# Reordered start-up, earlier split of the folded tail weights, and a residual split shared between two engines in the final tail

A Trainium2 kernel in raw Bass, reviewed for correctness before it was run.

## The reference

~~~python
import numpy as np
import jax
import jax.numpy as jnp
def _softmax(x, axis=-1):
    return jax.nn.softmax(x, axis=axis)
def _gelu(x):
    return jax.nn.gelu(x, approximate=True)
def _silu(x):
    return jax.nn.silu(x)
def _sigmoid(x):
    return jax.nn.sigmoid(x)
def _layernorm(x, axis=-1, eps=1e-05):
    m = jnp.mean(x, axis=axis, keepdims=True)
    v = jnp.var(x, axis=axis, keepdims=True)
    return (x - m) / jnp.sqrt(v + eps)
def _scatter_add(tgt, idx, src, axis=0):
    return tgt.at[idx].add(src)
def _segment_sum(src, seg, n):
    return jax.ops.segment_sum(src, seg, n)
kernel_name = 'mk_cond_resid_d4_seqx_r4_a94a6c'
def setup_inputs(seed: int=0):
    np.random.seed(seed)
    _w = jnp.asarray
    def _rec_inputs():
        import jax
        import jax.numpy as jnp
        _rk = jax.random.key(seed)
        x = 7.22e-05 + 1 * jax.random.normal(jax.random.fold_in(_rk, 1), (4, 512, 256), jnp.float32)
        _lenS = 512 - jax.random.randint(jax.random.fold_in(_rk, 7), (4,), 0, max(1, 512 // 4) + 1, jnp.int32)
        _lenS2 = 512 - jax.random.randint(jax.random.fold_in(_rk, 8), (4,), 0, max(1, 512 // 4) + 1, jnp.int32)
        cond_8 = -0.104238 + 1.01173 * jax.random.normal(jax.random.fold_in(_rk, 11), (4, 8), jnp.float32)
        return (x, cond_8)
    x, cond_8 = _rec_inputs()
    def _L0_cond_setup():
        import jax, jax.numpy as jnp
        import numpy as np
        TOP_K = 2
        NUM_MOE_LAYERS = 12
        def _gemma_mlp(x, gate_w, up_w, down_w):
            g = jnp.einsum('bsh,hi->bsi', x, gate_w)
            u = jnp.einsum('bsh,hi->bsi', x, up_w)
            return jnp.einsum('bsi,ih->bsh', jax.nn.gelu(g, approximate=True) * u, down_w)
        key = jax.random.key(seed)
        ks = jax.random.split(key, 8)
        B, S, H, I, E = (32, 64, 256, 1024, 8)
        std = 0.02
        return {'x': jax.random.normal(ks[0], (B, S, H), jnp.float32), 'router_logits': jax.random.normal(ks[1], (B, E), jnp.float32), 'skill_gate': jax.random.normal(ks[2], (E, H, I), jnp.float32) * std, 'skill_up': jax.random.normal(ks[3], (E, H, I), jnp.float32) * std, 'skill_down': jax.random.normal(ks[4], (E, I, H), jnp.float32) * std, 'shared_gate': jax.random.normal(ks[5], (H, I), jnp.float32) * std, 'shared_up': jax.random.normal(ks[6], (H, I), jnp.float32) * std, 'shared_down': jax.random.normal(ks[7], (I, H), jnp.float32) * std}
    _L0_cond_all = _L0_cond_setup()
    _L0_cond_in = {k: v for k, v in _L0_cond_all.items() if k in ('skill_gate', 'skill_up', 'skill_down', 'shared_gate', 'shared_up', 'shared_down')}
    del _L0_cond_all
    def _L1_cond_setup():
        import jax, jax.numpy as jnp
        import numpy as np
        B, S, D = (16, 512, 256)
        E, H = (8, 512)
        key = jax.random.key(seed)
        ks = jax.random.split(key, 8)
        scale = 0.02
        x = jax.random.normal(ks[0], (B, S, D), dtype=jnp.float32)
        opcode_onehot = jax.random.uniform(ks[1], (B, E), dtype=jnp.float32)
        W_up = jax.random.normal(ks[2], (E, H, D), dtype=jnp.float32) * scale
        b_up = jnp.zeros((E, H), dtype=jnp.float32)
        W_gate = jax.random.normal(ks[3], (E, H, D), dtype=jnp.float32) * scale
        b_gate = jnp.zeros((E, H), dtype=jnp.float32)
        W_down = jax.random.normal(ks[4], (E, D, H), dtype=jnp.float32) * scale
        b_down = jnp.zeros((E, D), dtype=jnp.float32)
        return {'x': x, 'opcode_onehot': opcode_onehot, 'W_up': W_up, 'b_up': b_up, 'W_gate': W_gate, 'b_gate': b_gate, 'W_down': W_down, 'b_down': b_down}
    _L1_cond_all = _L1_cond_setup()
    _L1_cond_in = {k: v for k, v in _L1_cond_all.items() if k in ('W_up', 'b_up', 'W_gate', 'b_gate', 'W_down', 'b_down')}
    del _L1_cond_all
    def _L2_cond_setup():
        import jax, jax.numpy as jnp
        import numpy as np
        key = jax.random.key(seed)
        k1, k2, k3, k4, k5 = jax.random.split(key, 5)
        B, N, T, O, G = (32, 64, 256, 256, 8)
        x = jax.random.normal(k1, (B, N, T), dtype=jnp.float32)
        y = jax.random.uniform(k2, (B, G), dtype=jnp.float32)
        weight = jax.random.normal(k3, (G, O, T), dtype=jnp.float32) * (1.0 / np.sqrt(T))
        mask = jax.random.uniform(k4, (O, T), dtype=jnp.float32)
        bias = jax.random.normal(k5, (O,), dtype=jnp.float32)
        return {'x': x, 'y': y, 'weight': weight, 'mask': mask, 'bias': bias}
    _L2_cond_all = _L2_cond_setup()
    _L2_cond_in = {k: v for k, v in _L2_cond_all.items() if k in ('weight', 'mask', 'bias')}
    del _L2_cond_all
    def _L3_cond_setup():
        import jax, jax.numpy as jnp
        import numpy as np
        R = 16
        ALPHA = 32.0
        SCALING = ALPHA / R
        key = jax.random.key(seed)
        ks = jax.random.split(key, 6)
        B, T, C, O, E = (16, 375, 256, 256, 8)
        x = jax.random.normal(ks[0], (B, T, C), dtype=jnp.float32)
        w = jax.random.uniform(ks[1], (B, E), dtype=jnp.float32)
        W_base = jax.random.normal(ks[2], (O, C), dtype=jnp.float32) * 0.02
        b_base = jax.random.normal(ks[3], (O,), dtype=jnp.float32) * 0.02
        As = jax.random.normal(ks[4], (E, R, C), dtype=jnp.float32) * 0.02
        Bs = jax.random.normal(ks[5], (E, O, R), dtype=jnp.float32) * 0.02
        return {'x': x, 'w': w, 'W_base': W_base, 'b_base': b_base, 'As': As, 'Bs': Bs}
    _L3_cond_all = _L3_cond_setup()
    _L3_cond_in = {k: v for k, v in _L3_cond_all.items() if k in ('W_base', 'b_base', 'As', 'Bs')}
    del _L3_cond_all
    return {'x': x, 'cond_8': cond_8, 'L0_cond_skill_gate': _L0_cond_in['skill_gate'], 'L0_cond_skill_up': _L0_cond_in['skill_up'], 'L0_cond_skill_down': _L0_cond_in['skill_down'], 'L0_cond_shared_gate': _L0_cond_in['shared_gate'], 'L0_cond_shared_up': _L0_cond_in['shared_up'], 'L0_cond_shared_down': _L0_cond_in['shared_down'], 'L1_cond_W_up': _L1_cond_in['W_up'], 'L1_cond_b_up': _L1_cond_in['b_up'], 'L1_cond_W_gate': _L1_cond_in['W_gate'], 'L1_cond_b_gate': _L1_cond_in['b_gate'], 'L1_cond_W_down': _L1_cond_in['W_down'], 'L1_cond_b_down': _L1_cond_in['b_down'], 'L2_cond_weight': _L2_cond_in['weight'], 'L2_cond_mask': _L2_cond_in['mask'], 'L2_cond_bias': _L2_cond_in['bias'], 'L3_cond_W_base': _L3_cond_in['W_base'], 'L3_cond_b_base': _L3_cond_in['b_base'], 'L3_cond_As': _L3_cond_in['As'], 'L3_cond_Bs': _L3_cond_in['Bs']}
def reference(x, cond_8, L0_cond_skill_gate, L0_cond_skill_up, L0_cond_skill_down, L0_cond_shared_gate, L0_cond_shared_up, L0_cond_shared_down, L1_cond_W_up, L1_cond_b_up, L1_cond_W_gate, L1_cond_b_gate, L1_cond_W_down, L1_cond_b_down, L2_cond_weight, L2_cond_mask, L2_cond_bias, L3_cond_W_base, L3_cond_b_base, L3_cond_As, L3_cond_Bs):
    import jax
    import jax.numpy as jnp
    def _L0_cond_ref(x, router_logits, skill_gate, skill_up, skill_down, shared_gate, shared_up, shared_down):
        import jax, jax.numpy as jnp
        import numpy as np
        TOP_K = 2
        NUM_MOE_LAYERS = 12
        def _gemma_mlp(x, gate_w, up_w, down_w):
            g = jnp.einsum('bsh,hi->bsi', x, gate_w)
            u = jnp.einsum('bsh,hi->bsi', x, up_w)
            return jnp.einsum('bsi,ih->bsh', jax.nn.gelu(g, approximate=True) * u, down_w)
        B = x.shape[0]
        E = skill_gate.shape[0]
        rw = jax.nn.softmax(router_logits.astype(jnp.float32), axis=-1)
        w, sel = jax.lax.top_k(rw, TOP_K)
        w = w / w.sum(axis=-1, keepdims=True)
        w = w.astype(x.dtype)
        scale = 1.0 / NUM_MOE_LAYERS
        w = scale * w + (1.0 - scale) * jax.lax.stop_gradient(w)
        dense_w = jnp.zeros((B, E), x.dtype).at[jnp.arange(B)[:, None], sel].add(w)
        def step(acc, params):
            g, u, d, we = params
            return (acc + we[:, None, None] * _gemma_mlp(x, g, u, d), None)
        out, _ = jax.lax.scan(step, jnp.zeros_like(x), (skill_gate, skill_up, skill_down, dense_w.T))
        out = out + _gemma_mlp(x, shared_gate, shared_up, shared_down)
        return out
    def _L1_cond_ref(x, opcode_onehot, W_up, b_up, W_gate, b_gate, W_down, b_down):
        import jax, jax.numpy as jnp
        import numpy as np
        B, S, D = (16, 512, 256)
        E, H = (8, 512)
        expert = jnp.argmax(opcode_onehot, axis=-1)
        wu, bu = (W_up[expert], b_up[expert])
        wg, bg = (W_gate[expert], b_gate[expert])
        wd, bd = (W_down[expert], b_down[expert])
        up = jnp.einsum('bsd,bhd->bsh', x, wu) + bu[:, None, :]
        gate = jnp.einsum('bsd,bhd->bsh', x, wg) + bg[:, None, :]
        hidden = jax.nn.silu(up) * gate
        out = jnp.einsum('bsh,bdh->bsd', hidden, wd) + bd[:, None, :]
        return out
    def _L2_cond_ref(x, y, weight, mask, bias):
        import jax, jax.numpy as jnp
        import numpy as np
        masked_w = weight * mask[None, :, :]
        w_bot = jnp.einsum('bg,got->bot', y, masked_w)
        return jnp.einsum('bnt,bot->bno', x, w_bot) + bias
    def _L3_cond_ref(x, w, W_base, b_base, As, Bs):
        import jax, jax.numpy as jnp
        import numpy as np
        R = 16
        ALPHA = 32.0
        SCALING = ALPHA / R
        out = jnp.einsum('btc,oc->bto', x, W_base) + b_base
        h = jnp.einsum('btc,erc->bter', x, As)
        lora = jnp.einsum('bter,eor,be->bto', h, Bs, w)
        return out + lora * SCALING
    x = x + _L0_cond_ref(x, cond_8, L0_cond_skill_gate, L0_cond_skill_up, L0_cond_skill_down, L0_cond_shared_gate, L0_cond_shared_up, L0_cond_shared_down)
    x = x + _L1_cond_ref(x, cond_8, L1_cond_W_up, L1_cond_b_up, L1_cond_W_gate, L1_cond_b_gate, L1_cond_W_down, L1_cond_b_down)
    x = x + _L2_cond_ref(x, cond_8, L2_cond_weight, L2_cond_mask, L2_cond_bias)
    x = x + _L3_cond_ref(x, cond_8, L3_cond_W_base, L3_cond_b_base, L3_cond_As, L3_cond_Bs)
    return x
_drawn_inputs = setup_inputs
def setup_inputs(seed=0):
    import zlib
    import numpy as np
    out = dict(_drawn_inputs(seed))
    spreads = {'L1_cond_b_up': (0.0, 0.8), 'L1_cond_b_gate': (0.0, 0.8), 'L1_cond_b_down': (0.0, 0.1)}
    factors = {'L3_cond_b_base': 6.989}
    for name, (base, spread) in spreads.items():
        noise = np.random.default_rng([zlib.crc32(name.encode()), seed]).standard_normal(out[name].shape)
        drawn = base * np.exp(spread * noise) if base else spread * noise
        out[name] = jnp.asarray(drawn.astype(out[name].dtype))
    for name, factor in factors.items():
        out[name] = (out[name] * factor).astype(out[name].dtype)
    return out
~~~

## The kernel before

This version passed the check below.

Parts that the change does not touch are left out, as marked.

~~~python
import numpy as np
import concourse.bass as bass
from concourse import mybir
from contextlib import ExitStack
F32 = mybir.dt.float32
F32R = mybir.dt.float32r
I32 = mybir.dt.int32
U32 = mybir.dt.uint32
ALU = mybir.AluOpType
ACT = mybir.ActivationFunctionType
AX = mybir.AxisListType
P = 128
B, S, D = 4, 512, 256
E = 8
I0 = 1024
H1 = 512
R = 16
KD = D // P
NQ = S // P
MLP_CHUNKS = I0 // P
CH = 3 * MLP_CHUNKS
C1 = H1 // P
PIECES = CH // 2
RAW_SLOTS = 3
W_SLOTS = 4
KIND = 2 * 3
SCALE = 1.0 / 12
LORA_SCALE = 32.0 / R
PICK = 5 + E
HALF = S // 2
PREP_AT = {1: ("route",), 2: ("x", 1), 3: ("x", 2), 4: ("x", 3), 5: ("turn",), 8: ("bias",), 9: ("rows",)}
PREPS = [("x", 0)] + [PREP_AT[i] for i in sorted(PREP_AT)]
L1_AFTER = 5
X2_AT = L1_AFTER + 1
OUT_AT = 8
C_AT = 11
A_FROM = 9
A_SPLIT_AT = A_FROM + E + 2
CA_AT = CH - 1
CA_SPLIT_AT = 1
XSUM_AT = 22
TURN_AT = 17
SPLIT_AHEAD = 2
WARM = (7, 6)
def first(b):
    return isinstance(b, int) and b == 0
def pairs_before(b):
    return 0 if first(b) else b * (CH + 2 * C1) - C1
def hiddens_before(b):
    return 0 if first(b) else b * (CH + C1) - C1
def splits_done(b, i):
    return b * (CH - 2) + i + 1
def tails_before(b):
    return b * 3 - 1 + len(PREPS) if not first(b) else len(PREPS)
def schedule(tail):
# ... lines 56 to 66 left out
SCHED = {False: schedule(False), True: schedule(True)}
ORDER = {later: list(SCHED[later][0]) for later in SCHED}
def hidden_of(b, i):
    return SCHED[not first(b)][1]["L0", i]
def pair_of(b, what, i):
    return SCHED[not first(b)][0][what, i]
ROUTE_STEPS = 13
A_STEPS = E + 3
def product_of(b, what):
    return ("out", "c", "ca").index(what) + 1 - first(b)
def half_slot(m):
    return slice(None), (m % 4) // 2, slice((m % 2) * HALF, (m % 2 + 1) * HALF)
def last_of_slot(m):
    return m - 3 if m >= 4 else m // 2 - 1
def raw_slot(p):
    return (p - 1) % RAW_SLOTS if p else RAW_SLOTS - 1
def raw_uses(b, p):
# ... lines 84 to 86 left out
def build(nc, t):
    ctx = ExitStack()
    with ctx:
        def sb(name, shape, dt=F32):
            return ctx.enter_context(nc.sbuf_tensor(name, shape, dt))
        def sem(name):
            return ctx.enter_context(nc.semaphore(name))
# ... lines 94 to 161 left out
        wpart = sb("wpart", [B, 2])
        warm = hid[:, 0, 0:P]
        pick_diag = sb("pick_diag", [B, B, PICK])
        picks = sb("picks", [P, B, PICK])
        chosen = sb("chosen", [1, B * 3], I32)
        cond_t = sb("cond_t", [E, B])
        y_lora = sb("y_lora", [P, B])
        bias1_raw = sb("bias1_raw", [P, 2 * C1 + KD])
        bias1 = sb("bias1", [P, 2 * C1 + KD])
        mine = sb("mine", [P, PICK])
        bank_a = [ctx.enter_context(nc.psum_tensor(f"bank_a{n}", [P, S], F32)) for n in range(2)]
        bank_b = [ctx.enter_context(nc.psum_tensor(f"bank_b{n}", [P, S], F32)) for n in range(2)]
        out0 = ctx.enter_context(nc.psum_tensor("out0", [P, KD, S], F32))
        tail = ctx.enter_context(nc.psum_tensor("tail", [P, KD, S], F32))
        raw_in = [sem(f"raw_in{s}") for s in range(RAW_SLOTS)]
        first_in = [sem(f"first_in{c}") for c in range(2)]
        x0_in = [sem(f"x0_in{k}") for k in range(KD)]
        x_in = [None] + [sem(f"x_in{b}") for b in range(1, B)]
        cond_in = sem("cond_in")
# ... lines 181 to 211 left out
        a2_step = sem("a2_step")
        weights_f = sem("weights_f")
        weights_hi = sem("weights_hi")
        weights_lo = sem("weights_lo")
        bias1_staged = sem("bias1_staged")
        mine_staged = sem("mine_staged")
        out_ready = sem("out_ready")
        warm_ready = sem("warm_ready")
        x0_turned = sem("x0_turned")
        bank0_done = sem("bank0_done")
        end_hi = sem("end_hi")
        end_f = sem("end_f")
        end_lo = sem("end_lo")
        end_rows = sem("end_rows")
        block = ctx.enter_context(nc.Block())
        def wait(eng, semaphore, value):
            if not (isinstance(value, int) and value <= 0):
                eng.wait_ge(semaphore, value)
        def batch_cols(b):
            return bass.ds(b * S, S)
        def split_slots(i):
            if i < 2:
# ... lines 234 to 237 left out
        def _(sp):
            def load_piece(p, after, gate, up, down):
                s, c = raw_slot(p), (2 * p) % MLP_CHUNKS
                if after is not None:
                    sp.wait_ge(split_lo, after)
                cols = slice(c * P, (c + 2) * P)
                for n, w in ((0, gate), (2, up)):
# ... lines 245 to 261 left out
            for c in range(2):
                cols = slice(c * P, (c + 1) * P)
                for n, w in ((0, shared[0]), (2, shared[1])):
                    sp.dma_start(raw[:, raw_slot(0), n:n + 2, cols],
                                 w.rearrange("(k p) i -> p k i", p=P)[:, :, cols]).then_inc(first_in[c], 16)
                sp.dma_start(raw[:, raw_slot(0), 4:6, cols], shared[2][cols, :].rearrange("p (j d) -> p j d", j=KD))\
                  .then_inc(first_in[c], 16)
            load_piece(1, None, *shared)
            load_piece(2, None, *shared)
# ... lines 271 to 288 left out
        def _(pool):
# ... lines 290 to 310 left out
            pool.dma_start(mask_nat[:, :].rearrange("p (k d) -> p k d", k=KD),
                           t["L2_cond_mask"].rearrange("(k p) d -> p k d", p=P)).then_inc(w2_in, 16)
            pool.wait_ge(tail_ready, PREPS.index(("x", B - 1)) + 1)
            for k in range(KD):
                pool.dma_start(w2_raw[:, :, k * D:(k + 1) * D],
# ... lines 316 to 331 left out
            pool.wait_ge(chosen_ready, 1)
            pool.wait_ge(tail_free, len(PREPS))
            load_l1(0)
            with pool.Fori(1, B) as b:
# ... lines 336 to 342 left out
        def _(act):
            def split(b, i):
                p = i // 2
                if i < 2:
                    act.wait_ge(first_in[i], 48)
                else:
                    act.wait_ge(raw_in[raw_slot(p)], 64 * raw_uses(b, p))
                if i >= 2:
                    if i - W_SLOTS >= 2:
                        wait(act, down_done, hiddens_before(b) + hidden_of(b, i - W_SLOTS) + 1)
                    elif not first(b):
                        last = max(c for c in range(CH) if c >= 2 and (c - i) % W_SLOTS == 0)
                        act.wait_ge(down_done, hiddens_before(b) - CH + last + 1)
                nc.scalar.activation(split_slots(i)[0], raw[:, raw_slot(p), :, (i % 2) * P:(i % 2 + 1) * P],
                                     ACT.Copy).then_inc(split_hi, 1)
            def activate(b, n, pair, func, bias=None):
                act.wait_ge(a_ready, pairs_before(b) + pair + 1)
                wait(act, hid_lo_ready, hiddens_before(b) + n - 1)
                kw = {} if bias is None else {"bias": bias}
                nc.scalar.activation(hid[:, n % 2], bank_a[pair % 2][:, :], func, **kw).then_inc(act_ready, 1)
            def hidden_hi(b, n):
                act.wait_ge(hid_ready, hiddens_before(b) + n + 1)
                wait(act, down_done, hiddens_before(b) + n - 1)
                nc.scalar.activation(hid_hi[:, n % 2], hid[:, n % 2], ACT.Copy).then_inc(hid_hi_ready, 1)
            def prep_hi(what):
                if what[0] == "x":
                    for k in range(KD):
                        if what[1] == 0 and k == 0:
                            act.wait_ge(x0_turned, 1)
                        else:
                            act.wait_ge(tail_ready, PREPS.index(what) + 1)
                        nc.scalar.activation(x_hi[:, k, batch_cols(what[1])], tail[:, k, :], ACT.Copy)\
                            .then_inc(x_hi_ready, 1)
                if what[0] == "bias":
                    act.wait_ge(l3_in, 48)
                    nc.scalar.activation(a3_hi[:, :], a3, ACT.Copy).then_inc(l3_hi, 1)
                    act.wait_ge(tail_free, PREPS.index(("turn",)) + 1)
                    nc.scalar.activation(b3_y_hi[:, :], b3_y, ACT.Copy).then_inc(l3_hi, 1)
            def turn_chunk_hi(b, c):
                pair = pair_of(b, "turn", c)
                flat = w1_hi[:, c].rearrange("p n m -> p (n m)")
                act.wait_ge(b_ready, pairs_before(b) + pair + 1)
                nc.scalar.activation(flat[:, 0:4 * P], bank_a[pair % 2][:, :], ACT.Copy).then_inc(turn_hi, 1)
                nc.scalar.activation(flat[:, 4 * P:6 * P], bank_b[pair % 2][:, 0:2 * P], ACT.Copy).then_inc(turn_hi, 1)
            def l1_chunks(b, n0, pair0):
                for c in range(C1):
                    if c == 0:
                        act.wait_ge(bias1_staged, b)
                    activate(b, n0 + c, pair0 + c, ACT.Silu, bias1[:, c:c + 1])
                    hidden_hi(b, n0 + c)
            def weights_split_hi(hi, whole, ready):
                act.wait_ge(*ready)
                nc.scalar.activation(hi[:, :], whole, ACT.Copy).then_inc(weights_hi, 1)
            def residual_hi(b, stage):
                for k in range(KD):
                    act.wait_ge(xs_ready, 4 * (b - 1) + 2 * stage + k + 1)
                    nc.scalar.activation(xs_hi[:, k], xs[:, k], ACT.Copy).then_inc(xs_hi_ready, 1)
            def last_l1():
                act.wait_ge(bias1_staged, B)
                for m in range(2 * C1):
                    slot = half_slot(m)
                    act.wait_ge(a_ready, pairs_before(B) + m + 1)
                    act.wait_ge(hid_lo_ready, hiddens_before(B) + last_of_slot(m))
                    nc.scalar.activation(hid[slot], bank_a[m % 2][:, 0:HALF], ACT.Silu,
                                         bias=bias1[:, m % C1:m % C1 + 1]).then_inc(act_ready, 1)
                    act.wait_ge(hid_ready, hiddens_before(B) + m + 1)
                    act.wait_ge(down_done, hiddens_before(B) + last_of_slot(m))
                    nc.scalar.activation(hid_hi[slot], hid[slot], ACT.Copy).then_inc(hid_hi_ready, 1)
                    if m == CA_SPLIT_AT:
                        weights_split_hi(ca_hi, tail[:, 1, :], (tail_ready, tails_before(B)))
            def batch(b, with_tail):
                for i in range(CH):
                    n, pair = hidden_of(b, i), pair_of(b, "L0", i)
                    activate(b, n, pair, ACT.Gelu_apprx_tanh)
                    if i + SPLIT_AHEAD < CH:
                        split(b, i + SPLIT_AHEAD)
                    hidden_hi(b, n)
                    if first(b) and i in PREP_AT:
                        prep_hi(PREP_AT[i])
                    if with_tail:
                        if i == 0:
                            residual_hi(b, 0)
                        if i == CA_SPLIT_AT:
                            weights_split_hi(ca_hi, tail[:, 1, :], (tail_ready, tails_before(b)))
                        if i == L1_AFTER:
                            l1_chunks(b, n + 1, pair + 1)
                        if i == X2_AT:
                            residual_hi(b, 1)
                    if i == C_AT:
                        weights_split_hi(c3_hi, c3[:, :], (weights_f, b + 1))
                    if i == A_SPLIT_AT:
                        weights_split_hi(a2_hi, a2[:, :], (a2_step, A_STEPS * (b + 1)))
                    if TURN_AT <= i < TURN_AT + C1:
                        turn_chunk_hi(b, i - TURN_AT)
            act.wait_ge(route_step, 3)
            nc.scalar.activation(expo[:, :], logits[:, :], ACT.Exp, bias=neg_max[:, :],
                                 accum_out=zsum[:, :]).then_inc(exp_done, 1)
            split(0, 0)
            prep_hi(("x", 0))
            split(0, 1)
            batch(0, False)
            with act.Fori(1, B) as b:
                batch(b, True)
            last_l1()
        @block.vector
        def _(dve):
            def split(b, i):
                dve.wait_ge(split_hi, splits_done(b, i))
                hi, lo = split_slots(i)
                nc.vector.tensor_tensor(lo, raw[:, raw_slot(i // 2), :, (i % 2) * P:(i % 2 + 1) * P],
                                        hi.bitcast(F32), ALU.subtract).then_inc(split_lo, 1)
            def hidden(b, n, pair, weight=None, bias=None):
                dve.wait_ge(act_ready, hiddens_before(b) + n + 1)
                dve.wait_ge(b_ready, pairs_before(b) + pair + 1)
                tile, bank = hid[:, n % 2], bank_b[pair % 2][:, :]
# ... lines 458 to 464 left out
            def hidden_lo(b, n):
                dve.wait_ge(hid_hi_ready, hiddens_before(b) + n + 1)
                nc.vector.tensor_tensor(hid_lo[:, n % 2], hid[:, n % 2], hid_hi[:, n % 2].bitcast(F32),
                                        ALU.subtract).then_inc(hid_lo_ready, 1)
            def turn_chunk_lo(b, c):
                pair = pair_of(b, "turn", c)
# ... lines 471 to 474 left out
                nc.vector.tensor_tensor(lo[:, 4 * P:6 * P], bank_b[pair % 2][:, 0:2 * P],
                                        hi[:, 4 * P:6 * P].bitcast(F32), ALU.subtract).then_inc(turn_lo, 1)
            def l1_chunks(b, n0, pair0):
                for c in range(C1):
# ... lines 479 to 482 left out
            def stage_bias1(b):
                dve.wait_ge(w1_in, 96 * b)
                nc.vector.tensor_copy(bias1[:, :], bias1_raw[:, :]).then_inc(bias1_staged, 1)
            def stage_mine(b):
                nc.vector.tensor_copy(mine[:, :], picks[:, bass.ds(b, 1)].rearrange("p a c -> p (a c)"))\
# ... lines 488 to 507 left out
            def c3_sum(b):
                dve.wait_ge(tail_ready, tails_before(b) + product_of(b, "c"))
                nc.vector.tensor_tensor(c3[:, :], tail[:, 0, :], base_t[:, :, :].rearrange("p k d -> p (k d)"), ALU.add)\
                    .then_inc(weights_f, 1)
            def weights_split_lo(b, n, hi, lo, whole):
                dve.wait_ge(weights_hi, 3 * b + n)
                nc.vector.tensor_tensor(lo[:, :], whole, hi[:, :].bitcast(F32), ALU.subtract).then_inc(weights_lo, 1)
            def residual_lo(b, stage):
                for k in range(KD):
                    dve.wait_ge(xs_hi_ready, 4 * (b - 1) + 2 * stage + k + 1)
                    nc.vector.tensor_tensor(xs_lo[:, k], xs[:, k], xs_hi[:, k].bitcast(F32), ALU.subtract)\
                        .then_inc(xs_lo_ready, 1)
            def x_sum(b):
                for k in range(KD):
                    cols = batch_cols(b)
                    nc.vector.tensor_tensor(xs[:, k], x_lo[:, k, cols].bitcast(F32), x_hi[:, k, cols].bitcast(F32),
                                            ALU.add).then_inc(xsum_ready, 1)
            def x1(b):
                dve.wait_ge(down_done, hiddens_before(b))
                dve.wait_ge(xsum_ready, 2 * b)
                for k in range(KD):
                    nc.vector.tensor_tensor(xs[:, k], out0[:, k, :], xs[:, k], ALU.add).then_inc(xs_ready, 1)
                residual_lo(b, 0)
            def x2(b, n_last):
                dve.wait_ge(down_done, hiddens_before(b) + n_last + 1)
                for k in range(KD):
                    nc.vector.scalar_tensor_tensor(xs[:, k], tail[:, k, :], bias1[:, 2 * C1 + k:2 * C1 + k + 1],
                                                   xs[:, k], ALU.add, ALU.add).then_inc(xs_ready, 1)
                residual_lo(b, 1)
            def output_rows(b, q, tiles, sums):
                row = bias_all[:, bass.ds(b - 1, 1)].broadcast_to([P, tiles, D])
                nc.vector.tensor_tensor(out_sb[:, q:q + tiles], sums.rearrange("p (q d) -> p q d", q=tiles), row,
                                        ALU.add).then_inc(out_ready, 1)
            def output(b):
                dve.wait_ge(tail_ready, tails_before(b) + product_of(b, "out"))
                dve.wait_ge(rows_moved, 16 * b)
                for h in range(2):
                    output_rows(b, 2 * h, 2, tail[:, h, :])
            def end_residual(stage, h, products, done):
                cols, n = slice(h * HALF, (h + 1) * HALF), 2 * KD * stage + KD * h
                def add(out, k):
                    if stage == 0:
                        return nc.vector.tensor_tensor(out, products[:, k, cols], xs[:, k, cols], ALU.add)
                    return nc.vector.scalar_tensor_tensor(out, products[:, k, cols], bias1[:, 2 * C1 + k:2 * C1 + k + 1],
                                                          xs[:, k, cols], ALU.add, ALU.add)
                for k in range(KD):
                    dve.wait_ge(*done[k])
                    add(xs_hi[:, k, cols], k).then_inc(end_hi, 1)
                for k in range(KD):
                    add(xs[:, k, cols], k).then_inc(end_f, 1)
                dve.wait_ge(end_hi, n + KD)
                for k in range(KD):
                    dve.wait_ge(end_f, n + k + 1)
                    nc.vector.tensor_tensor(xs_lo[:, k, cols], xs[:, k, cols], xs_hi[:, k, cols].bitcast(F32),
                                            ALU.subtract).then_inc(end_lo, 1)
            def last_tail():
                for m in range(2 * C1):
                    slot, c = half_slot(m), m % C1
                    dve.wait_ge(act_ready, hiddens_before(B) + m + 1)
                    dve.wait_ge(b_ready, pairs_before(B) + m + 1)
                    nc.vector.scalar_tensor_tensor(hid[slot], bank_b[m % 2][:, 0:HALF], bias1[:, C1 + c:C1 + c + 1],
                                                   hid[slot], ALU.add, ALU.mult).then_inc(hid_ready, 1)
                    dve.wait_ge(hid_hi_ready, hiddens_before(B) + m + 1)
                    nc.vector.tensor_tensor(hid_lo[slot], hid[slot], hid_hi[slot].bitcast(F32), ALU.subtract)\
                        .then_inc(hid_lo_ready, 1)
                    if m == 0:
                        end_residual(0, 1, out0, ((down_done, hiddens_before(B)),) * 2)
                    if m == CA_SPLIT_AT:
                        weights_split_lo(B, 0, ca_hi, ca_lo, tail[:, 1, :])
                    if m == C1 + 1:
                        end_residual(1, 0, tail, ((down_done, hiddens_before(B) + C1),) * 2)
                end_residual(1, 1, out0, ((bank0_done, 2), (down_done, hiddens_before(B) + 2 * C1)))
                dve.wait_ge(rows_moved, 16 * B)
                for n, (q, tiles, sums) in enumerate(((0, 2, bank_a[0][:, :]), (2, 1, bank_a[1][:, 0:D]),
                                                      (3, 1, bank_b[1][:, 0:D]))):
                    dve.wait_ge(end_rows, n + 1)
                    output_rows(B, q, tiles, sums)
            steps = [0]
            def chain(ins):
                steps[0] += 1
                ins.then_inc(prep_step, 1)
                dve.wait_ge(prep_step, steps[0])
            def prep(what):
                use = PREPS.index(what)
                if what[0] != "x":
                    dve.wait_ge(tail_ready, use + 1)
                if what[0] == "x":
                    for k in range(KD):
                        cols = batch_cols(what[1])
                        dve.wait_ge(x_hi_ready, 2 * what[1] + k + 1)
                        ins = nc.vector.tensor_tensor(x_lo[:, k, cols], tail[:, k, :], x_hi[:, k, cols].bitcast(F32),
                                                      ALU.subtract)
# ... lines 600 to 625 left out
                else:
# ... lines 627 to 633 left out
                    ins = nc.vector.tensor_tensor(b3_y_lo[:, :], b3_y, b3_y_hi[:, :].bitcast(F32), ALU.subtract)
                ins.then_inc(tail_free, 1)
            route_steps = [0]
            def step(ins):
# ... lines 638 to 640 left out
            def route_maximum():
# ... lines 642 to 644 left out
                step(nc.vector.tensor_scalar(neg_max[:, :], top_l[:, 0:1], -1.0, None, ALU.mult))
            def route_shares():
                dve.wait_ge(exp_done, 1)
                step(nc.vector.reciprocal(zrec[:, :], zsum[:, :]))
# ... lines 649 to 664 left out
            def batch(b, with_tail):
                for i in range(CH):
                    n, pair = hidden_of(b, i), pair_of(b, "L0", i)
                    if i == MLP_CHUNKS:
                        dve.wait_ge(mine_staged, b + 1)
                    m = i // MLP_CHUNKS
                    hidden(b, n, pair, weight=mine[:, m - 1:m] if m else None)
                    if i + SPLIT_AHEAD < CH:
                        split(b, i + SPLIT_AHEAD)
                    hidden_lo(b, n)
                    if first(b) and i in PREP_AT:
                        prep(PREP_AT[i])
                    if with_tail:
                        if i == 0:
                            x1(b)
                            stage_mine(b)
                            stage_bias1(b)
                        if i == CA_SPLIT_AT:
                            weights_split_lo(b, 0, ca_hi, ca_lo, tail[:, 1, :])
                        if i == L1_AFTER:
                            l1_chunks(b, n + 1, pair + 1)
                        if i == X2_AT:
                            x2(b, hidden_of(b, L1_AFTER) + C1)
                        if i == OUT_AT:
                            output(b)
                    if i == C_AT:
                        c3_sum(b)
                        weights_split_lo(b, 1, c3_hi, c3_lo, c3[:, :])
                    if A_FROM <= i <= A_FROM + E + 1:
                        a2_steps(b, i)
                    if i == A_SPLIT_AT:
                        weights_split_lo(b, 2, a2_hi, a2_lo, a2[:, :])
                    if TURN_AT <= i < TURN_AT + C1:
                        turn_chunk_lo(b, i - TURN_AT)
                    if i == XSUM_AT:
                        x_sum(b)
            nc.vector.memset(warm, 0.0).then_inc(warm_ready, 1)
            nc.vector.memset(ones[:, :], 1.0).then_inc(const_dve, 1)
            route_maximum()
            split(0, 0)
            prep(("x", 0))
            split(0, 1)
            route_shares()
            batch(0, False)
            with dve.Fori(1, B) as b:
                batch(b, True)
            stage_bias1(B)
            dve.wait_ge(xsum_ready, 2 * B)
            end_residual(0, 0, out0, ((bank0_done, 1), (down_done, hiddens_before(B))))
            dve.wait_ge(bias1_staged, B)
            last_tail()
        @block.tensor
        def _(pe):
# ... lines 718 to 728 left out
            def down(b, n, weights, banks, start, stop):
                hi, lo = weights
                pe.wait_ge(hid_hi_ready, hiddens_before(b) + n + 1)
                for j in range(KD):
                    nc.tensor.matmul(banks[:, j, :], hi[:, 4 + j], hid_hi[:, n % 2], start=start, stop=False)
                    nc.tensor.matmul(banks[:, j, :], lo[:, 4 + j], hid_hi[:, n % 2], start=False, stop=False)
                pe.wait_ge(hid_lo_ready, hiddens_before(b) + n + 1)
                for j in range(KD):
                    ins = nc.tensor.matmul(banks[:, j, :], hi[:, 4 + j], hid_lo[:, n % 2], start=False, stop=stop)
                ins.then_inc(down_done, 1)
            def turn_chunk(b, c):
                pair = pair_of(b, "turn", c)
# ... lines 741 to 752 left out
            def wait_pair_free(b, pair):
                if pair >= 2:
                    what, i = ORDER[not first(b)][pair - 2]
                    if what == "turn":
                        pe.wait_ge(turn_lo, C1 * b + i + 1)
                    else:
                        pe.wait_ge(hid_ready, hiddens_before(b) + SCHED[not first(b)][1][what, i] + 1)
                elif not first(b):
                    pe.wait_ge(hid_ready, hiddens_before(b) - 1 + pair)
            def first_gate_up():
                (hi, lo), cols = split_slots(0), slice(0, S)
                banks = ((bank_a[0][:, :], 0), (bank_b[0][:, :], 2))
                pe.wait_ge(split_hi, 1)
                for k in range(KD):
                    pe.wait_ge(x_hi_ready, k + 1)
                    for bank, n in banks:
                        nc.tensor.matmul(bank, hi[:, n + k], x_hi[:, k, cols], start=k == 0, stop=False)
                pe.wait_ge(split_lo, 1)
                for bank, n in banks:
                    for k in range(KD):
                        nc.tensor.matmul(bank, lo[:, n + k], x_hi[:, k, cols], start=False, stop=False)
                pe.wait_ge(tail_free, 1)
                for (bank, n), done in zip(banks, (a_ready, b_ready)):
                    for k in range(KD):
                        ins = nc.tensor.matmul(bank, hi[:, n + k], x_lo[:, k, cols], start=False, stop=k == KD - 1)
                    ins.then_inc(done, 1)
            def l0_gate_up(b, i):
                if first(b) and i == 0:
                    return first_gate_up()
                if i >= 2 or first(b):
                    pe.wait_ge(split_lo, splits_done(b, i))
                gate_up(b, pair_of(b, "L0", i), split_slots(i),
                        lambda k: x_hi[:, k, batch_cols(b)], lambda k: x_lo[:, k, batch_cols(b)])
# ... lines 786 to 791 left out
            def last_down_banks():
                hi, lo = split_slots(CH - 1)
                tile = (hiddens_before(B) - 1) % 2
                pe.wait_ge(hid_lo_ready, hiddens_before(B))
                for j, done in ((0, bank0_done), (1, down_done)):
                    product(out0[:, j, :], hi[:, 4 + j], lo[:, 4 + j], hid_hi[:, tile], hid_lo[:, tile], False, True)\
# ... lines 798 to 807 left out
            def c_product(b):
                if first(b):
                    pe.wait_ge(tail_free, len(PREPS))
                else:
                    pe.wait_ge(out_ready, 2 * b)
                for k in range(KD):
                    rows, cols = slice(k * P, (k + 1) * P), bass.ds(b * D, D)
                    ins = product(tail[:, 0, k * D:(k + 1) * D], a3_hi[:, rows], a3_lo[:, rows],
                                  b3_y_hi[:, cols], b3_y_lo[:, cols], True, True)
                ins.then_inc(tail_ready, 1)
            def ca_product(b):
                pe.wait_ge(weights_lo, 3 * b + 2)
                for j in range(KD):
                    for k in range(KD):
                        rows = slice(k * D + j * P, k * D + (j + 1) * P)
                        cols = slice(k * D, (k + 1) * D)
                        ins = product(tail[:, 1, j * D:(j + 1) * D], a2_hi[:, rows], a2_lo[:, rows],
                                      c3_hi[:, cols], c3_lo[:, cols], k == 0, k == KD - 1)
                ins.then_inc(tail_ready, 1)
            def x4_tiles(tiles, bank_of):
                for q in tiles:
# ... lines 829 to 834 left out
            def x4(b):
                pe.wait_ge(xs_lo_ready, 4 * (b - 1) + 4)
                x4_tiles(range(NQ), lambda q: tail[:, q // 2, (q % 2) * D:(q % 2 + 1) * D]).then_inc(tail_ready, 1)
            def last_tail():
                def first_halves():
                    items = ((0, 0), (0, 2), (1, 0), (1, 2))
                    place = lambda m, n: (bank_b if n else bank_a)[m][:, 0:HALF]
                    for k in range(KD):
                        pe.wait_ge(end_hi, k + 1)
                        for m, n in items:
                            if k == 0 and n == 0:
                                pe.wait_ge(hid_ready, hiddens_before(B) + m - 1)
                            nc.tensor.matmul(place(m, n), w1_hi[:, m, n + k], xs_hi[:, k, 0:HALF], start=k == 0, stop=False)
                            nc.tensor.matmul(place(m, n), w1_lo[:, m, n + k], xs_hi[:, k, 0:HALF], start=False, stop=False)
                    pe.wait_ge(end_lo, KD)
                    for m, n in items:
                        for k in range(KD):
                            ins = nc.tensor.matmul(place(m, n), w1_hi[:, m, n + k], xs_lo[:, k, 0:HALF],
                                                   start=False, stop=k == KD - 1)
                        ins.then_inc(b_ready if n else a_ready, 1)
                def gate_up_half(m):
                    h, c = m // C1, m % C1
                    cols = slice(h * HALF, (h + 1) * HALF)
                    pe.wait_ge(end_lo, KD * (h + 1))
                    pe.wait_ge(hid_ready, hiddens_before(B) + m - 1)
                    for bank, n, done in ((bank_a, 0, a_ready), (bank_b, 2, b_ready)):
                        for k in range(KD):
# ... lines 862 to 864 left out
                def down_half(m):
                    h, c = m // C1, m % C1
                    cols, slot = slice(h * HALF, (h + 1) * HALF), half_slot(m)
                    pe.wait_ge(hid_lo_ready, hiddens_before(B) + m + 1)
                    for j in range(KD):
                        ins = product((tail, out0)[h][:, j, cols], w1_hi[:, c, 4 + j], w1_lo[:, c, 4 + j],
                                      hid_hi[slot], hid_lo[slot], c == 0, c == C1 - 1)
                        if m == 2 * C1 - 1 and j == 0:
                            ins.then_inc(bank0_done, 1)
                    ins.then_inc(down_done, 1)
                def last_x4():
                    tiles = ((bank_a[1][:, 0:D], 2), (bank_b[1][:, 0:D], 3))
                    rows = lambda q: slice(q * P, (q + 1) * P)
                    for k in range(KD):
                        cols = slice(k * D, (k + 1) * D)
                        pe.wait_ge(end_hi, 3 * KD + k + 1)
                        for bank, q in tiles:
                            nc.tensor.matmul(bank, xs_hi[:, k, rows(q)], ca_hi[:, cols], start=k == 0, stop=False)
                            nc.tensor.matmul(bank, xs_hi[:, k, rows(q)], ca_lo[:, cols], start=False, stop=False)
                    pe.wait_ge(end_lo, 4 * KD)
                    for bank, q in tiles:
                        for k in range(KD):
                            ins = nc.tensor.matmul(bank, xs_lo[:, k, rows(q)], ca_hi[:, k * D:(k + 1) * D],
                                                   start=False, stop=k == KD - 1)
                        ins.then_inc(end_rows, 1)
# ... lines 890 to 897 left out
                down_half(2 * C1 - 1)
                pe.wait_ge(end_lo, 3 * KD)
                x4_tiles((0, 1), lambda q: bank_a[0][:, q * D:(q + 1) * D]).then_inc(end_rows, 1)
                last_x4()
            def prep(what):
                use = PREPS.index(what)
                wait(pe, tail_free, use)
                one = lambda out, lhs, rhs: nc.tensor.matmul(out, lhs, rhs, start=True, stop=True)
                if what[0] == "x":
# ... lines 907 to 909 left out
                    for k in range(KD):
# ... lines 911 to 915 left out
                        if b == 0 and k == 0:
                            ins.then_inc(x0_turned, 1)
                elif what[0] == "route":
                    pe.wait_ge(route_step, ROUTE_STEPS)
# ... lines 920 to 934 left out
                else:
                    rows = tail[0:B, 0, 0:D]
                    nc.tensor.matmul(rows, u3_y[:, :], b3_t[:, :], start=True, stop=False)
                    for k in range(KD):
                        ins = nc.tensor.matmul(rows, bias2_m[:, k], base_t[:, k], start=False, stop=k == KD - 1)
                ins.then_inc(tail_ready, 1)
            def batch(b, with_tail):
                for i in range(CH):
# ... lines 943 to 983 left out
INPUTS = ["x", "cond_8", "L0_cond_skill_gate", "L0_cond_skill_up", "L0_cond_skill_down", "L0_cond_shared_gate",
# ... lines 985 to 987 left out
def kernel(**inputs):
# ... lines 989 to 994 left out
    for name in INPUTS:
        a = np.ascontiguousarray(inputs[name])
        arrays[f"in_{name}"] = a
        tensors[name] = nc.dram_tensor(f"in_{name}", a.shape, mybir.dt.from_np(a.dtype), kind="ExternalInput").ap()
    tensors["out"] = nc.dram_tensor("out_x4", (B, S, D), mybir.dt.float32, kind="ExternalOutput").ap()
# ... lines 1000 to 1003 left out
~~~

## The change

The change shortens the start and the end of the kernel. At the start, the first weight chunk is split in two parts interleaved with the first x tile, so gate/up matmuls can begin before the down weights are split; routing arithmetic moves behind the first chunk. The ca weights are split in the batch that produces them rather than early in the next one. In the last tail, ScalarE rounds the second half of the first residual in place of VectorE, and a dummy Silu brings its activation table in early.

~~~diff
--- before.py
+++ after.py
@@ -27,22 +27,21 @@
 SCALE = 1.0 / 12
 LORA_SCALE = 32.0 / R
 PICK = 5 + E
 HALF = S // 2
-PREP_AT = {1: ("route",), 2: ("x", 1), 3: ("x", 2), 4: ("x", 3), 5: ("turn",), 8: ("bias",), 9: ("rows",)}
+PREP_AT = {1: ("x", 1), 2: ("route",), 3: ("x", 2), 4: ("x", 3), 5: ("turn",), 8: ("bias",), 9: ("rows",)}
 PREPS = [("x", 0)] + [PREP_AT[i] for i in sorted(PREP_AT)]
 L1_AFTER = 5
 X2_AT = L1_AFTER + 1
 OUT_AT = 8
 C_AT = 11
 A_FROM = 9
 A_SPLIT_AT = A_FROM + E + 2
 CA_AT = CH - 1
-CA_SPLIT_AT = 1
 XSUM_AT = 22
 TURN_AT = 17
 SPLIT_AHEAD = 2
-WARM = (7, 6)
+WARM = (7, 1)
 def first(b):
     return isinstance(b, int) and b == 0
 def pairs_before(b):
     return 0 if first(b) else b * (CH + 2 * C1) - C1
@@ -167,8 +166,9 @@
         cond_t = sb("cond_t", [E, B])
         y_lora = sb("y_lora", [P, B])
         bias1_raw = sb("bias1_raw", [P, 2 * C1 + KD])
         bias1 = sb("bias1", [P, 2 * C1 + KD])
+        spare = sb("spare", [P, 1])
         mine = sb("mine", [P, PICK])
         bank_a = [ctx.enter_context(nc.psum_tensor(f"bank_a{n}", [P, S], F32)) for n in range(2)]
         bank_b = [ctx.enter_context(nc.psum_tensor(f"bank_b{n}", [P, S], F32)) for n in range(2)]
         out0 = ctx.enter_context(nc.psum_tensor("out0", [P, KD, S], F32))
@@ -217,11 +217,14 @@
         mine_staged = sem("mine_staged")
         out_ready = sem("out_ready")
         warm_ready = sem("warm_ready")
         x0_turned = sem("x0_turned")
+        first_hi = sem("first_hi")
+        first_lo = sem("first_lo")
         bank0_done = sem("bank0_done")
         end_hi = sem("end_hi")
         end_f = sem("end_f")
+        end_half1 = sem("end_half1")
         end_lo = sem("end_lo")
         end_rows = sem("end_rows")
         block = ctx.enter_context(nc.Block())
         def wait(eng, semaphore, value):
@@ -365,13 +368,10 @@
                 wait(act, down_done, hiddens_before(b) + n - 1)
                 nc.scalar.activation(hid_hi[:, n % 2], hid[:, n % 2], ACT.Copy).then_inc(hid_hi_ready, 1)
             def prep_hi(what):
                 if what[0] == "x":
-                    for k in range(KD):
-                        if what[1] == 0 and k == 0:
-                            act.wait_ge(x0_turned, 1)
-                        else:
-                            act.wait_ge(tail_ready, PREPS.index(what) + 1)
+                    act.wait_ge(tail_ready, PREPS.index(what) + 1)
+                    for k in range(KD):
                         nc.scalar.activation(x_hi[:, k, batch_cols(what[1])], tail[:, k, :], ACT.Copy)\
                             .then_inc(x_hi_ready, 1)
                 if what[0] == "bias":
                     act.wait_ge(l3_in, 48)
@@ -398,8 +398,9 @@
                     act.wait_ge(xs_ready, 4 * (b - 1) + 2 * stage + k + 1)
                     nc.scalar.activation(xs_hi[:, k], xs[:, k], ACT.Copy).then_inc(xs_hi_ready, 1)
             def last_l1():
                 act.wait_ge(bias1_staged, B)
+                nc.scalar.activation(spare[:, :], bias1[:, 0:1], ACT.Silu)
                 for m in range(2 * C1):
                     slot = half_slot(m)
                     act.wait_ge(a_ready, pairs_before(B) + m + 1)
                     act.wait_ge(hid_lo_ready, hiddens_before(B) + last_of_slot(m))
@@ -407,10 +408,12 @@
                                          bias=bias1[:, m % C1:m % C1 + 1]).then_inc(act_ready, 1)
                     act.wait_ge(hid_ready, hiddens_before(B) + m + 1)
                     act.wait_ge(down_done, hiddens_before(B) + last_of_slot(m))
                     nc.scalar.activation(hid_hi[slot], hid[slot], ACT.Copy).then_inc(hid_hi_ready, 1)
-                    if m == CA_SPLIT_AT:
-                        weights_split_hi(ca_hi, tail[:, 1, :], (tail_ready, tails_before(B)))
+                    if m == 0:
+                        for k in range(KD):
+                            act.wait_ge(end_f, KD + k + 1)
+                            nc.scalar.activation(xs_hi[:, k, HALF:S], xs[:, k, HALF:S], ACT.Copy).then_inc(end_half1, 1)
             def batch(b, with_tail):
                 for i in range(CH):
                     n, pair = hidden_of(b, i), pair_of(b, "L0", i)
                     activate(b, n, pair, ACT.Gelu_apprx_tanh)
@@ -421,25 +424,31 @@
                         prep_hi(PREP_AT[i])
                     if with_tail:
                         if i == 0:
                             residual_hi(b, 0)
-                        if i == CA_SPLIT_AT:
-                            weights_split_hi(ca_hi, tail[:, 1, :], (tail_ready, tails_before(b)))
                         if i == L1_AFTER:
                             l1_chunks(b, n + 1, pair + 1)
                         if i == X2_AT:
                             residual_hi(b, 1)
                     if i == C_AT:
                         weights_split_hi(c3_hi, c3[:, :], (weights_f, b + 1))
+                    if i == CA_AT:
+                        weights_split_hi(ca_hi, tail[:, 1, :], (tail_ready, tails_before(b) + product_of(b, "ca")))
                     if i == A_SPLIT_AT:
                         weights_split_hi(a2_hi, a2[:, :], (a2_step, A_STEPS * (b + 1)))
                     if TURN_AT <= i < TURN_AT + C1:
                         turn_chunk_hi(b, i - TURN_AT)
             act.wait_ge(route_step, 3)
             nc.scalar.activation(expo[:, :], logits[:, :], ACT.Exp, bias=neg_max[:, :],
                                  accum_out=zsum[:, :]).then_inc(exp_done, 1)
-            split(0, 0)
-            prep_hi(("x", 0))
+            def first_x_hi(k, ready):
+                act.wait_ge(ready, 1)
+                nc.scalar.activation(x_hi[:, k, 0:S], tail[:, k, :], ACT.Copy).then_inc(x_hi_ready, 1)
+            first_x_hi(0, x0_turned)
+            act.wait_ge(first_in[0], 48)
+            nc.scalar.activation(res_hi[:, 0, 0:4], raw[:, raw_slot(0), 0:4, 0:P], ACT.Copy).then_inc(first_hi, 1)
+            first_x_hi(1, tail_ready)
+            nc.scalar.activation(res_hi[:, 0, 4:6], raw[:, raw_slot(0), 4:6, 0:P], ACT.Copy).then_inc(split_hi, 1)
             split(0, 1)
             batch(0, False)
             with act.Fori(1, B) as b:
                 batch(b, True)
@@ -543,9 +552,10 @@
                 dve.wait_ge(rows_moved, 16 * b)
                 for h in range(2):
                     output_rows(b, 2 * h, 2, tail[:, h, :])
             def end_residual(stage, h, products, done):
-                cols, n = slice(h * HALF, (h + 1) * HALF), 2 * KD * stage + KD * h
+                cols, n = slice(h * HALF, (h + 1) * HALF), KD * (2 * stage + h)
+                n_hi = KD * (stage + h)
                 def add(out, k):
                     if stage == 0:
                         return nc.vector.tensor_tensor(out, products[:, k, cols], xs[:, k, cols], ALU.add)
                     return nc.vector.scalar_tensor_tensor(out, products[:, k, cols], bias1[:, 2 * C1 + k:2 * C1 + k + 1],
@@ -554,9 +564,9 @@
                     dve.wait_ge(*done[k])
                     add(xs_hi[:, k, cols], k).then_inc(end_hi, 1)
                 for k in range(KD):
                     add(xs[:, k, cols], k).then_inc(end_f, 1)
-                dve.wait_ge(end_hi, n + KD)
+                dve.wait_ge(end_hi, n_hi + KD)
                 for k in range(KD):
                     dve.wait_ge(end_f, n + k + 1)
                     nc.vector.tensor_tensor(xs_lo[:, k, cols], xs[:, k, cols], xs_hi[:, k, cols].bitcast(F32),
                                             ALU.subtract).then_inc(end_lo, 1)
@@ -570,11 +580,16 @@
                     dve.wait_ge(hid_hi_ready, hiddens_before(B) + m + 1)
                     nc.vector.tensor_tensor(hid_lo[slot], hid[slot], hid_hi[slot].bitcast(F32), ALU.subtract)\
                         .then_inc(hid_lo_ready, 1)
                     if m == 0:
-                        end_residual(0, 1, out0, ((down_done, hiddens_before(B)),) * 2)
-                    if m == CA_SPLIT_AT:
-                        weights_split_lo(B, 0, ca_hi, ca_lo, tail[:, 1, :])
+                        for k in range(KD):
+                            nc.vector.tensor_tensor(xs[:, k, HALF:S], out0[:, k, HALF:S], xs[:, k, HALF:S],
+                                                    ALU.add).then_inc(end_f, 1)
+                    if m == 1:
+                        for k in range(KD):
+                            dve.wait_ge(end_half1, k + 1)
+                            nc.vector.tensor_tensor(xs_lo[:, k, HALF:S], xs[:, k, HALF:S],
+                                                    xs_hi[:, k, HALF:S].bitcast(F32), ALU.subtract).then_inc(end_lo, 1)
                     if m == C1 + 1:
                         end_residual(1, 0, tail, ((down_done, hiddens_before(B) + C1),) * 2)
                 end_residual(1, 1, out0, ((bank0_done, 2), (down_done, hiddens_before(B) + 2 * C1)))
                 dve.wait_ge(rows_moved, 16 * B)
@@ -671,17 +686,17 @@
                     hidden(b, n, pair, weight=mine[:, m - 1:m] if m else None)
                     if i + SPLIT_AHEAD < CH:
                         split(b, i + SPLIT_AHEAD)
                     hidden_lo(b, n)
+                    if first(b) and i == 0:
+                        route_shares()
                     if first(b) and i in PREP_AT:
                         prep(PREP_AT[i])
                     if with_tail:
                         if i == 0:
                             x1(b)
                             stage_mine(b)
                             stage_bias1(b)
-                        if i == CA_SPLIT_AT:
-                            weights_split_lo(b, 0, ca_hi, ca_lo, tail[:, 1, :])
                         if i == L1_AFTER:
                             l1_chunks(b, n + 1, pair + 1)
                         if i == X2_AT:
                             x2(b, hidden_of(b, L1_AFTER) + C1)
@@ -691,8 +706,10 @@
                         c3_sum(b)
                         weights_split_lo(b, 1, c3_hi, c3_lo, c3[:, :])
                     if A_FROM <= i <= A_FROM + E + 1:
                         a2_steps(b, i)
+                    if i == CA_AT:
+                        weights_split_lo(b, 3, ca_hi, ca_lo, tail[:, 1, :])
                     if i == A_SPLIT_AT:
                         weights_split_lo(b, 2, a2_hi, a2_lo, a2[:, :])
                     if TURN_AT <= i < TURN_AT + C1:
                         turn_chunk_lo(b, i - TURN_AT)
@@ -700,12 +717,20 @@
                         x_sum(b)
             nc.vector.memset(warm, 0.0).then_inc(warm_ready, 1)
             nc.vector.memset(ones[:, :], 1.0).then_inc(const_dve, 1)
             route_maximum()
-            split(0, 0)
-            prep(("x", 0))
+            def first_x_lo(k):
+                dve.wait_ge(x_hi_ready, k + 1)
+                return nc.vector.tensor_tensor(x_lo[:, k, 0:S], tail[:, k, :], x_hi[:, k, 0:S].bitcast(F32), ALU.subtract)
+            first_x_lo(0)
+            dve.wait_ge(first_hi, 1)
+            nc.vector.tensor_tensor(res_lo[:, 0, 0:4], raw[:, raw_slot(0), 0:4, 0:P], res_hi[:, 0, 0:4].bitcast(F32),
+                                    ALU.subtract).then_inc(first_lo, 1)
+            first_x_lo(1).then_inc(tail_free, 1)
+            dve.wait_ge(split_hi, 1)
+            nc.vector.tensor_tensor(res_lo[:, 0, 4:6], raw[:, raw_slot(0), 4:6, 0:P], res_hi[:, 0, 4:6].bitcast(F32),
+                                    ALU.subtract).then_inc(split_lo, 1)
             split(0, 1)
-            route_shares()
             batch(0, False)
             with dve.Fori(1, B) as b:
                 batch(b, True)
             stage_bias1(B)
@@ -761,14 +786,14 @@
                     pe.wait_ge(hid_ready, hiddens_before(b) - 1 + pair)
             def first_gate_up():
                 (hi, lo), cols = split_slots(0), slice(0, S)
                 banks = ((bank_a[0][:, :], 0), (bank_b[0][:, :], 2))
-                pe.wait_ge(split_hi, 1)
+                pe.wait_ge(first_hi, 1)
                 for k in range(KD):
                     pe.wait_ge(x_hi_ready, k + 1)
                     for bank, n in banks:
                         nc.tensor.matmul(bank, hi[:, n + k], x_hi[:, k, cols], start=k == 0, stop=False)
-                pe.wait_ge(split_lo, 1)
+                pe.wait_ge(first_lo, 1)
                 for bank, n in banks:
                     for k in range(KD):
                         nc.tensor.matmul(bank, lo[:, n + k], x_hi[:, k, cols], start=False, stop=False)
                 pe.wait_ge(tail_free, 1)
@@ -876,9 +901,9 @@
                     tiles = ((bank_a[1][:, 0:D], 2), (bank_b[1][:, 0:D], 3))
                     rows = lambda q: slice(q * P, (q + 1) * P)
                     for k in range(KD):
                         cols = slice(k * D, (k + 1) * D)
-                        pe.wait_ge(end_hi, 3 * KD + k + 1)
+                        pe.wait_ge(end_hi, 2 * KD + k + 1)
                         for bank, q in tiles:
                             nc.tensor.matmul(bank, xs_hi[:, k, rows(q)], ca_hi[:, cols], start=k == 0, stop=False)
                             nc.tensor.matmul(bank, xs_hi[:, k, rows(q)], ca_lo[:, cols], start=False, stop=False)
                     pe.wait_ge(end_lo, 4 * KD)
~~~

## The check

The check is the build for the chip, then a run in the instruction-level simulator with its race detector on. The run must end, and the outputs must be finite and agree with the reference within bounds. The ways it can end:

A. it passes
B. a data race: two accesses to the same memory (SBUF, PSUM or DRAM) that nothing orders, a PSUM bank conflict among them
C. a semaphore race: a wait that different increments can meet, or an increment or clear that is not ordered with a wait and can change what the wait sees
D. deadlock or hang: instructions wait on each other for ever, whether the build finds the cycle, the simulator stops, or the run times out
E. NaN or inf turns up in an output or on the way
F. wrong values: finite, but they differ from the reference by more than the check allows
G. a read of memory that was never written or still holds another tile's data, or an access out of bounds
H. the build refuses the kernel: no space, an operand or instruction that the hardware rules do not allow, or a check of the builder such as low-precision accumulation
I. the chip stops the program with an error

## The review, before the run

**`ca_hi`/`ca_lo` (split moved to `i == CA_AT`).**
- Counts: `weights_hi` now rises c3, a2, ca in each batch, so ca is number 3b+3. `weights_split_lo(b, 3, ...)` waits for exactly that; c3 and a2 keep 3b+1 and 3b+2. `ca_product` still waits `weights_lo` 3b+2.
- `tail_ready`: `tails_before(b) + product_of(b, "ca")` is 8+2=10 for batch 0 and 10+3=13 for batch 1. These equal `tails_before(b+1)`, the value waited on before.
- Overwrite of the old ca: PE issues x4(b), then c, then ca. The `tail_ready` wait therefore covers x4's reads of both tiles.
- `tail[:, 1, :]`: the next writer is the L1 down product, which needs a later `hid_hi_ready`. That follows both split reads in engine order.
- Deadlock: ScalarE and VectorE finish `hidden_hi` and `hidden_lo` for chunk 23 before waiting. PE cannot need anything they still hold back, whether ca comes before or after its down product. PE's batch body is not shown, so this place deserves the least trust.

**First chunk.**
- `first_hi` and `first_lo` cover entries 0:4. `first_gate_up` reads `n + k` in {0,1,2,3}, so that is enough.
- Entries 4:6 feed `down(0, 0)`, which has no direct wait on that part. The chain holds: VectorE lo 4:6, then `hidden(0)`, `hid_ready`, ScalarE `hidden_hi(0)`, `hid_hi_ready`, PE. The gate/up of chunk 1 also waits `split_lo` 2.
- `split_hi` and `split_lo` still gain one each for chunk 0, so the SP raw-slot waits keep their meaning. The final lo comes after every read of that raw half.
- `x_hi_ready` reaches 1 then 2, and `tail_free` gains one after the second x_lo. Bank 0 of `tail` is read after `x0_turned` and bank 1 after `tail_ready`.

**Preparation order.**
- The shown waits use `PREPS.index`, so swapping route and x1 shifts producer and consumers together. x3 keeps index 4, so Pool's wait is the same.
- `route_shares()` runs on VectorE at i=0 and completes `route_step` 13 without PE's route prep. PE needs it at i=2, so there is no cycle.
- `mine_staged` is first needed at i=8.
- x1 must be loaded without waiting for the routing choice. The x loads are not shown, but Pool waits on x3's `tail_ready` before its `chosen_ready` wait, which fits.

**Final tail counters (KD=2).**
- `end_hi`: stage (0,0) gives 2, (1,0) gives 4, (1,1) gives 6. `n_hi + KD` is 2, 4, 6, and `last_x4` waits 5 and 6, which are the (1,1) writes.
- `end_f`: 2, then the m==0 adds make 4, then 6 and 8. ScalarE waits 3 and 4; the (1,0) waits are 5 and 6; the (1,1) waits are 7 and 8.
- `end_lo`: 2, 4, 6, 8. `gate_up_half` for the second half waits 4, x4 waits 6 and `last_x4` waits 8.
- `end_half1`: ScalarE adds two, and VectorE waits 1 then 2.
- The m==0 add dropped its `down_done` wait, but `end_residual(0, 0, ...)` already waited `bank0_done` 1 and `down_done` `hiddens_before(B)` on VectorE.
- VectorE's read of its own `xs` at m==1 is ordered through `end_f`, ScalarE and `end_half1`.
- `out0` is overwritten only from m=4, behind `hid_lo_ready`.
- No cycle: VectorE's m==0 adds need nothing from ScalarE's new copy. ScalarE reaches m=1 after that copy, and PE's `first_halves` already supplies pairs 0 and 1.

**Remaining places.**
- `spare` is written once and never read; `bias1` is staged and not rewritten afterwards.
- ScalarE's Copy into `xs_hi` is the operation `residual_hi` already uses, so dtype and rounding agree.
- A smaller `WARM` only removes dummy matmuls.
- Slices of `raw`, `res_hi` and `res_lo` agree at [P,4,P] and [P,2,P].
- No shown use of `CA_SPLIT_AT` remains.

A 88%, B 4%, C 1%, D 3%, E 0.5%, F 1.5%, G 0.5%, H 1%, I 0.5%.

Forecast: A.

## The result

The version passed the check.

## Which parts matter

Each of these was run through the same check:

- the change without its part at lines 440 to 558 (from `split(0, 0)`) of the kernel before: deadlocked ("DeadlockException: Deadlock detected! / simulate(): machine quiescent with 17 timeline(s) still parked — deadlock: /   core 0 I-1306: parked on SemWait { wait: SyncWait { sync_type: semaphore, id: 151, ant_name: Some("first_hi"), wait_mode: sem_ge_imm, wait_value: Some(1), wait_reg: None }, receive_overhead_ns: 7 }")
- the change without its part at lines 704 to 880 (from `split(0, 0)`) of the kernel before: was refused by the build ("AssertionError: [23] /   line 456, in build: @block.vector /   line 725, in _: batch(0, False)")

## Why

**Rotated split of `ca`.** In each batch the splits run at i = 11 (c3), 19 (a2) and 23 (ca). `weights_hi` therefore reaches 3b+1, 3b+2 and 3b+3, and `weights_split_lo(b, 3, ...)` waits for the last.
- The old code split the same product in the next batch as number 3(b+1)+0, which is the same total. `ca_product`'s wait on `weights_lo` 3b+2 still means a2.
- The `tail_ready` wait is unchanged in value. For b=3, `tails_before(3) + 3` is 16+3 = 19, and `tails_before(4)` is 19.
- That wait also covers PE's earlier x4 of the same batch, so the old `ca_hi` and `ca_lo` are no longer being read when they are overwritten.
- Keeping `weights_split_lo(b, 0, ...)` at the new place would have let VectorE read `ca_hi` before ScalarE had written it (not run).

**First chunk in two parts.** `first_hi` and `first_lo` cover entries 0:4, and `first_gate_up` reads entries 0 to 3. In the lines shown, PE reads entries 4:6 of this chunk in the down product.
- VectorE writes their lo part before `hidden(0)`. The chain `hid_ready`, `hidden_hi`, `hid_hi_ready` then holds PE back.
- `split_hi` and `split_lo` still gain one each, so later counts do not move.

One run tested this area. With ScalarE's old start restored, ScalarE issues `split(0, 0)` after its Exp and raises only `split_hi`. VectorE waits on `first_hi` after `first_x_lo(0)`, and PE waits on it at the head of `first_gate_up`.
- No instruction raises `first_hi`, so this is a missing producer and not a cycle.
- The message names `first_hi` with value 1. It does not say which of the two waits I-1306 is.

**Routing moved.** `exp_done` follows `route_step` 3, and PE waits for `ROUTE_STEPS` = 13, so `route_shares()` accounts for 10 steps. The second run kept both calls, and 3+10+10 = 23 matches `AssertionError: [23]`. The assertion itself is in omitted lines. VectorE now does these steps at i=0, and `PREP_AT` places the route preparation at i=2; PE's own place for it is in omitted lines. ("x", 3) keeps index 4 in `PREPS`, so Pool's wait is unchanged.

**Residual shared in the last tail.** `end_hi` now counts only VectorE's direct writes: 2, 4, 6.
- `n_hi = KD * (stage + h)` gives waits of 2, 4 and 6, and `last_x4` waits for 5 and 6.
- With the old `n`, stage (1,0) would wait for 6 after raising it to 4. With the old `3 * KD`, PE would wait for 7 where 6 is the most. Neither slip was reached by a run: the first left-out part stopped earlier on `first_hi`, the second at the build.

PE has no direct wait on ScalarE's write of `xs_hi[:, k, HALF:S]`. The order passes through VectorE. ScalarE waits for `end_f` 3 and 4, then raises `end_half1`. VectorE waits for that before raising `end_lo` to 3 and 4, and `gate_up_half` for the second half waits for `end_lo` 4.
- Earlier reads of that memory by x4 are covered by ScalarE's `tail_ready` 19 in the last batch.
- The m == 0 adds need no new wait, because `end_residual(0, 0, ...)` already waited for `bank0_done` 1 and `down_done`.
- The next write to that half of `out0` comes at m=4, behind `end_lo` 4.

**Not settled.** PE's batch body, the uses of `WARM` and part of the last tail's issue order are omitted. For those, only the passing run speaks. No run tested the `ca` move or the `end_hi` renumbering alone, and no run shows a saving of time.

## On a chip

The pass does not show the change's speed. The Trainium skill's page "ScalarE: Activation LUTs" says ScalarE functions are table approximations with per-function error budgets, so the error of `Silu` and `Gelu_apprx_tanh` on a chip is left open. Nothing shown says whether ScalarE's Copy into `xs_hi` rounds on the chip as VectorE's add did.

## The review in hindsight

The forecast was right. The deciding step was to write out every cumulative total: `weights_hi` at 3b+3, `end_hi` at 2, 4, 6, `end_f` up to 8, and `end_lo` 4 before the second half. With these, each moved producer could be matched to its waits. Tracing entries 4:6 to the first down product through `hidden_hi(0)` closed the other doubtful place. The remark that `route_shares()` completes step 13 fits the count of 23 in the refused build; where PE needs it is in omitted lines.

Two points were thinner than the rest. "A smaller `WARM` only removes dummy matmuls" was stated as fact, though the lines that use `WARM` are omitted; it should have been marked as an assumption. The review also did not spell out what keeps ScalarE's new write of `xs_hi[:, k, HALF:S]` behind x4's reads in the last batch. ScalarE's own `tail_ready` wait at `CA_AT` would have closed that.

## What to carry to other kernels

When a change adds a semaphore for part of an old step, check that the producer and every consumer moved together: with the producer left out here, the run parked on `first_hi`. When a step moves, check that its old call is gone, since a counted sequence issued twice shifts the later totals of its counter. When an engine takes over some increments of a counter, write out the new totals and compare every wait with them.
